# A change to a kernel

A Trainium2 kernel in raw Bass. Each change is traced through the code before it is run; then its result is given, and at the end why.

## The inputs

The reference program's inputs, by name, type and shape:

~~~text
x: float32 [32, 128, 128]
ctx_2048: float32 [32, 128, 256]
L0_attn_attn_mask: int32 [2, 256]
L0_attn_W_q: float32 [16, 128, 64]
L0_attn_W_k: float32 [16, 128, 64]
L0_attn_W_v: float32 [16, 128, 64]
L0_attn_W_o: float32 [16, 64, 128]
L0_attn_b_q: float32 [16, 64]
L0_attn_b_k: float32 [16, 64]
L0_attn_b_v: float32 [16, 64]
L0_attn_b_o: float32 [128]
L0_attn_ln_w: float32 [128]
L0_attn_ln_b: float32 [128]
L0_xattn_w_qkv: float32 [384, 128]
L0_xattn_w_proj: float32 [128, 128]
L0_xattn_b_proj: float32 [128]
L0_ffn_gate_w: float32 [8, 128]
L0_ffn_gate_proj_w: float32 [8, 256, 128]
L0_ffn_up_proj_w: float32 [8, 256, 128]
L0_ffn_down_proj_w: float32 [8, 128, 256]
~~~

## The kernel

This version passes the check below. Parts that the changes do not touch are left out, as marked.

~~~python
from contextlib import ExitStack
import concourse.bass as bass
from concourse import mybir
F32 = mybir.dt.float32
BF16 = mybir.dt.bfloat16
F16 = mybir.dt.float16
I32 = mybir.dt.int32
ALU = mybir.AluOpType
ACT = mybir.ActivationFunctionType
AX_X = mybir.AxisListType.X
P = 128
NB = 32
D = 128
H = 16
E1 = 64
PAIRS = H // 2
G1 = 4
HPG = H // G1
E2 = D // H
HALVES = 2
UNITS = 4
ROWS = 32
SHIFT = 16.0
X2_SCALE = 16.0
W2_SCALE = 16.0
QKV_SCALE = X2_SCALE * W2_SCALE
KEYS2 = 2 * P
NE = 8
HID = 256
HT = HID // P
TOPK = 2
TOKENS = NB * P
CAPACITY = int(1.25 * TOKENS / NE)
CB = 4
NC = NB // CB
EPS = 1e-5
X1_SCALE = 16.0
NORM_SCALE = 256.0
W_SCALE = 256.0
H_SCALE = 16.0
Z_SCALE = 4.0
MASKED = -3.0e38
def weight_banks(e):
    return ((0, 1), (2, 3))[e] if e < 2 else (6, 7)
def peel(body, b, steps):
    body(b, b % 2, lambda k: 0 <= b + k < NB, steps)
def run_batches(eng, first, last, body, steps, after={}):
    for b in range(first, 3):
        peel(body, b, steps)
        if b in after:
            after[b]()
    for b in range(3, last):
        peel(body, b, steps)
def run_joined(self_attention, cross_attention):
    for b, ahead in ((NB - 2, -2), (NB - 1, -1)):
        for g in range(G1):
            peel(self_attention, b, (g,))
            peel(cross_attention, ahead, (g,))
    peel(self_attention, NB, range(G1))
def unit_heads(u):
    return [(t, l) for t in (2 * (u // 2), 2 * (u // 2) + 1) for l in (2 * (u % 2), 2 * (u % 2) + 1)]
def back(b, parity, g, k, n):
    off, unit = divmod(g - k, n)
    return off, unit, (parity + off) % 2
def build(nc, x, ctx, W_q, W_k, W_v, W_o, b_q, b_k, b_v, b_o, ln_w, ln_b, w_qkv, w_proj, b_proj,
          gate_w, gate_proj_w, up_proj_w, down_proj_w, out):
    es = ExitStack()
    with es:
        def sb(name, shape, dt=F32):
            return es.enter_context(nc.sbuf_tensor(name, shape, dt))
        def sem(name):
            return es.enter_context(nc.semaphore(name))
# ... lines 73 to 77 left out
        ident = sb("ident", [P, P])
# ... lines 79 to 136 left out
        w2_hi = sb("w2_hi", [P, 3, P], F16)
        w2_lo = sb("w2_lo", [P, 3, P], F16)
# ... lines 139 to 141 left out
        k_sub = sb("k_sub", [P, 4, P], F16)
        q_part = sb("q_part", [P, 2, 4, P], F16)
        q_shifted = sb("q_shifted", [P, 2, 4, P], F16)
        kT2 = sb("kT2", [P, 3, 4, KEYS2], F16)
# ... lines 146 to 149 left out
        zT2 = sb("zT2", [P, P])
        rinv2 = sb("rinv2", [P, H])
        xn2 = sb("xn2", [P, D])
        xT2_hi = sb("xT2_hi", [P, P], F16)
        xT2_lo = sb("xT2_lo", [P, P], F16)
        xn3 = sb("xn3", [P, D])
        xT3 = sb("xT3", [P, P])
        logits = sb("logits", [P, NB, NE])
# ... lines 158 to 175 left out
        ps = [es.enter_context(nc.psum_tensor(f"ps{i}", [P, 512], F32)) for i in range(8)]
# ... lines 177 to 203 left out
        sa_residual = sem("sa_residual")
# ... lines 205 to 208 left out
        ca_xT_in_bank = sem("ca_xT_in_bank"); ca_xT_high = sem("ca_xT_high"); ca_xT_taken = sem("ca_xT_taken"); high_weights_ready = sem("high_weights_ready")
        ca_context_keys = sem("ca_context_keys"); ca_context_high = sem("ca_context_high")
        ca_keys_in_bank = sem("ca_keys_in_bank"); ca_keys_taken = sem("ca_keys_taken")
        ca_q_in_bank = sem("ca_q_in_bank"); ca_q_subgh = sem("ca_q_subgh"); ca_q_packed = sem("ca_q_packed")
        ca_k_in_bank = sem("ca_k_in_bank"); ca_k_subgh = sem("ca_k_subgh"); ca_k_packed = sem("ca_k_packed")
        ca_v_in_bank = sem("ca_v_in_bank"); ca_v_taken = sem("ca_v_taken")
# ... lines 215 to 220 left out
        ca_zT_in_bank = sem("ca_zT_in_bank"); ca_zT_taken = sem("ca_zT_taken")
# ... lines 222 to 224 left out
        ff_norm = sem("ff_norm"); ff_xT_in_bank = sem("ff_xT_in_bank"); ff_xT_taken = sem("ff_xT_taken")
        ff_x_high = sem("ff_x_high"); ff_x_split = sem("ff_x_split")
        logits_in_bank = sem("logits_in_bank"); logits_taken = sem("logits_taken")
# ... lines 228 to 237 left out
        def bcast(ap, n):
            return ap.unsqueeze(2).to_broadcast([ap.shape[0], ap.shape[1], n])
# ... lines 240 to 252 left out
            def context(b, parity, valid, steps):
                if valid(1):
                    n, np_ = b + 1, (parity + 1) % 2
                    if valid(0):
                        sp.wait_ge(context_loaded, 16 * n)
                    if valid(-1):
                        sp.wait_ge(ca_context_keys, n - 1)
                        sp.wait_ge(ca_context_values, n - 1)
                    sp.dma_start(ctx_row[:, np_, :], ctx[n, :, :]).then_inc(context_loaded, 16)
# ... lines 262 to 277 left out
        def _(pool):
# ... lines 279 to 333 left out
            def cross_attention(b, parity, valid, steps):
                for g in steps:
                    if g == 0 and valid(1):
                        n = b + 1
                        pool.wait_ge(context_loaded, 16 * n + 16)
                        if valid(-2):
                            pool.wait_ge(ca_values_applied, UNITS * (b - 2) + UNITS)
                        pool.sem_inc(alone)
                        nc.gpsimd.tensor_copy(va[:, n % 3, 0, :, 0:E2],
                                              ctx_row[:, n % 2, D:2 * D].rearrange("p (h e) -> p h e", e=E2)
                                              ).then_inc(ca_context_values, 1)
                    if g == 1 and valid(-3):
# ... lines 346 to 353 left out
                        if n > 0:
                            pool.wait_ge(ff_xT_in_bank, n)
                        nc.gpsimd.tensor_scalar(xn3[:, :], x_all[:, n, :], mv[:, 3, 0:1], rstd[:, 3:4],
                                                ALU.subtract, ALU.mult).then_inc(ff_norm, 1)
                    if g == 2 and valid(2):
                        n = b + 2
                        pool.wait_ge(ca_mean_var, n + 1)
                        pool.sem_inc(alone)
# ... lines 362 to 365 left out
                        if valid(1):
                            pool.wait_ge(ca_xT_in_bank, n)
                        nc.gpsimd.tensor_scalar(xn2[:, :], x_all[:, n, :], mv[:, 2, 0:1], rstd[:, 2:3],
                                                ALU.subtract, ALU.mult).then_inc(ca_norm, 1)
                    if g == 3 and valid(-3):
                        m = b - 3
                        pool.wait_ge(ff_xT_taken, m + 1)
                        pool.sem_inc(alone)
                        nc.gpsimd.tensor_copy(xnT_hi[:, m, :], xT3[:, :]).then_inc(ff_x_high, 1)
                        pool.wait_ge(ff_x_high, m + 1)
                        nc.gpsimd.tensor_tensor(xnT_lo[:, m, :], xT3[:, :], xnT_hi[:, m, :],
                                                ALU.subtract).then_inc(ff_x_split, 1)
                    if g == 3 and valid(2):
                        n = b + 2
                        pool.wait_ge(context_loaded, 16 * n + 16)
                        if valid(1):
                            pool.wait_ge(ca_keys_in_bank, n)
                        keys = ctx_row[:, n % 2, 0:D].rearrange("p (h e) -> p h e", e=E2)
                        pool.sem_inc(alone)
# ... lines 385 to 387 left out
                        nc.gpsimd.tensor_tensor(keys4[:, :, 1, :], keys, keys4[:, :, 0, :],
                                                ALU.subtract).then_inc(ca_context_keys, 1)
                    if g == 3 and valid(2):
                        n = b + 2
                        pool.wait_ge(ca_norm, n + 1)
                        nc.gpsimd.tensor_tensor(x_all[:, n, :], x_all[:, n, :], bp[:, :], ALU.add).then_inc(ca_bias_added, 1)
            def prepare():
                nc.gpsimd.memset(va[:, :, :, :, :], 0.0).then_inc(values_zeroed, 1)
                nc.gpsimd.memset(keys4[:, :, :, :], SHIFT)
                nc.gpsimd.memset(padded[:, :, :, :], 0.0)
                pool.wait_ge(values_zeroed, 1)
                nc.gpsimd.memset(va[:, :, :, :, E2:E2 + 1], 1.0).then_inc(values_zeroed, 1)
                pool.wait_ge(values_zeroed, 2)
                pool.wait_ge(row_biases_loaded, 32)
# ... lines 402 to 404 left out
            def split_weights(e):
                pool.wait_ge(weights_staged, e + 1)
                nc.gpsimd.tensor_tensor(w_lo[:, e, :, :], staged[:, e % 2, :, :], w_hi[:, e, :, :],
                                        ALU.subtract).then_inc(weights_split, 1)
            split_weights(0)
            split_weights(1)
            def experts(c, first):
                for e in range(NE):
                    t = NE * c + e
                    pool.wait_ge(hidden_high, HT * t + 1)
                    if not (first and e < 2):
                        pool.wait_ge(expert_output, t - 1)
                    nc.gpsimd.tensor_tensor(h_lo[:, e % 2, 0, :], hT[:, 0, :], h_hi[:, e % 2, 0, :],
                                            ALU.subtract).then_inc(hidden_low_first, 1)
                    if first and e + 2 < NE:
                        split_weights(e + 2)
# ... lines 421 to 424 left out
        def _(act):
# ... lines 426 to 436 left out
            def self_attention(b, parity, valid, steps):
                def copy_transposed(g):
                    off, u, _ = back(b, parity, g, 2, G1)
                    if valid(off):
                        act.wait_ge(sa_pT_in_bank, G1 * (b + off) + u + 1)
                        nc.scalar.copy(probsT[:, u, :], ps[6][:, :]).then_inc(sa_pT_taken, 1)
                def exponentials(u):
                    if valid(0):
                        act.wait_ge(sa_max, G1 * b + u + 1)
                        for i in range(HPG):
                            last = nc.scalar.activation(probs[:, u, i * P:(i + 1) * P],
                                                        ps[u][:, i * P:(i + 1) * P], ACT.Exp,
                                                        bias=nmax[:, u, i:i + 1])
                        last.then_inc(sa_exp, 1)
                for g in steps:
# ... lines 452 to 458 left out
                    if g == 2 and valid(-1):
# ... lines 460 to 462 left out
                        for half in range(HALVES):
                            act.wait_ge(sa_z_in_bank, HALVES * n + half + 1)
                            nc.scalar.activation(zT_hi[:, 4 * half:4 * half + 4, :], ps[half][:, :], ACT.Copy,
                                                 scale=Z_SCALE).then_inc(sa_z_high, 1)
                    if g == 2:
                        copy_transposed(2)
# ... lines 469 to 471 left out
                    if g == 3 and valid(1):
                        n, np_ = b + 1, (parity + 1) % 2
                        for half in range(2):
                            act.wait_ge(sa_projected, 6 * n + 5 + half)
                            nc.scalar.activation(v1[:, np_, 512 * half:512 * half + 512], ps[4 + half][:, :], ACT.Copy,
                                                 scale=1.0 / (X1_SCALE * W_SCALE)).then_inc(sa_v_taken, 1)
            def cross_attention(b, parity, valid, steps):
                near = 6 if valid(0) else 4
                for g in steps:
                    if g == 0 and valid(1):
                        n = b + 1
                        act.wait_ge(ca_q_in_bank, n + 1)
                        nc.scalar.activation(q_sub[:, :, :], ps[near][:, :], ACT.Identity,
                                             scale=low_q[:, 0:1]).then_inc(ca_q_subgh, 1)
                    if g == 0 and valid(-1):
                        n = b - 1
                        act.wait_ge(ca_shift_in_bank, n + 1)
                        nc.scalar.copy(q_shifted[:, n % 2, :, :], ps[5][:, :]).then_inc(ca_shifted, 1)
                    if g == 1 and valid(1):
                        n = b + 1
                        act.wait_ge(ca_k_in_bank, n + 1)
                        nc.scalar.activation(k_sub[:, :, :], ps[5][:, :], ACT.Identity, scale=low_k[:, 0:1],
                                             bias=k_bias[:, 0:1]).then_inc(ca_k_subgh, 1)
                    if g == 2 and valid(1):
                        n = b + 1
                        act.wait_ge(ca_keys_in_bank, n + 1)
                        nc.scalar.copy(kT2[:, n % 3, :, 0:P], ps[5][:, :].rearrange(
                            "p (t k) -> p t k", t=4)).then_inc(ca_keys_taken, 1)
                    if g == 3 and valid(1):
                        n = b + 1
                        act.wait_ge(ca_v_in_bank, n + 1)
                        nc.scalar.activation(va[:, n % 3, 1, :, 0:E2], ps[near][:, 0:P].rearrange(
                            "p (h e) -> p h e", e=E2), ACT.Copy, scale=1.0 / QKV_SCALE).then_inc(ca_v_taken, 1)
                    if g == 3 and valid(2):
                        act.wait_ge(ca_xT_in_bank, b + 3)
                        if valid(-3):
                            act.wait_ge(logits_in_bank, b - 2)
                        if valid(-2):
                            act.wait_ge(ca_zT_in_bank, b - 1)
                        nc.scalar.activation(xT2_hi[:, :], ps[7][:, 0:P], ACT.Copy, scale=X2_SCALE).then_inc(ca_xT_high, 1)
                    if valid(-1):
                        t = UNITS * (b - 1) + g
                        act.wait_ge(ca_scores_T, t + 1)
                        if t >= 2:
                            act.wait_ge(ca_values_applied, t - 1)
                        for a in range(2):
                            last = nc.scalar.activation(probsT[:, 2 * (t % 2) + a, :], ps[2 + a][:, :], ACT.Exp)
                        last.then_inc(ca_exp, 1)
                    if g == 0 and valid(-2):
                        n = b - 2
                        act.wait_ge(ca_values_applied, UNITS * n + UNITS)
                        nc.scalar.copy(z_aug, ps[4][:, :]).then_inc(ca_z_taken, 1)
            run_batches(act, -1, NB - 2, self_attention, range(G1))
            run_joined(self_attention, cross_attention)
# ... lines 526 to 528 left out
            def take_weights(e):
                act.wait_ge(weights_transposed, e + 1)
                if e >= 2:
                    act.wait_ge(weights_split, e - 1)
                for k, tiles in enumerate((slice(0, 2 * HT), slice(2 * HT, 3 * HT))):
                    bank = ps[weight_banks(e)[k]][:, 0:(tiles.stop - tiles.start) * P]
                    nc.scalar.activation(w_hi[:, e, tiles, :], bank, ACT.Copy, scale=W_SCALE)
                    last = nc.scalar.activation(staged[:, e % 2, tiles, :], bank, ACT.Copy, scale=W_SCALE)
                last.then_inc(weights_staged, 1)
            take_weights(0)
            take_weights(1)
            def experts(c, first):
                for e in range(NE):
                    for i in range(HT):
# ... lines 543 to 546 left out
                        nc.scalar.activation(silu[:, i, :], ps[i][:, :], ACT.Silu,
                                             scale=1.0 / (NORM_SCALE * W_SCALE)).then_inc(silu_ready, 1)
                    for i in range(HT):
                        n = HT * NE * c + HT * e + i
                        act.wait_ge(hidden_ready, n + 1)
                        if not (first and e < 2):
                            act.wait_ge(expert_output, NE * c + e - 1)
                        nc.scalar.copy(h_hi[:, e % 2, i, :], hT[:, i, :]).then_inc(hidden_high, 1)
                    if first and e + 2 < NE:
                        take_weights(e + 2)
# ... lines 557 to 560 left out
        def _(dve):
# ... lines 562 to 565 left out
                def maximum(u):
                    if valid(0):
                        dve.wait_ge(sa_scores, HALVES * b + u // 2 + 1)
                        nc.vector.reduce_max(nmax[:, u, :], ps[u][:, :].rearrange("p (h k) -> p h k", h=HPG),
                                             AX_X, negate=True).then_inc(sa_max, 1)
                def sums(off, u):
                    if valid(off):
                        t = G1 * (b + off) + u
                        dve.wait_ge(sa_exp, t + 1)
                        nc.vector.reduce_sum(rsum[:, u, :], probs[:, u, :].rearrange("p (h k) -> p h k", h=HPG),
                                             AX_X).then_inc(sa_sums, 1)
                        dve.wait_ge(sa_sums, t + 1)
                        nc.vector.reciprocal(rinv[:, u, :], rsum[:, u, :]).then_inc(sa_inverse_sums, 1)
# ... lines 579 to 639 left out
            def prepare():
                dve.wait_ge(biases_transposed, 1)
                nc.vector.tensor_scalar(bq[:, :], ps[1][:, 0:PAIRS], E1 ** -0.5, None, ALU.mult)
                nc.vector.tensor_copy(bk[:, :], ps[1][:, PAIRS:2 * PAIRS])
                nc.vector.tensor_copy(bv[:, :], ps[1][:, 2 * PAIRS:3 * PAIRS]).then_inc(biases_ready, 1)
                dve.wait_ge(biases_ready, 1)
                for i, w in enumerate((wq, wk, wv)):
                    dve.wait_ge(w1_high_ready, i + 1)
                    nc.vector.scalar_tensor_tensor(out=w1_lo[:, i, :, :], in0=w[:, :, :], scalar=W_SCALE,
                                                   in1=w1_hi[:, i, :, :], op0=ALU.mult,
                                                   op1=ALU.subtract).then_inc(w1_low_ready, 1)
            def prepare_cross():
# ... lines 652 to 661 left out
                for i, f in enumerate((E2 ** -0.5, 1.0, 1.0)):
                    nc.vector.scalar_tensor_tensor(out=w2_lo[:, i, :], in0=wqkvT[:, i, :], scalar=f * W2_SCALE,
                                                   in1=w2_hi[:, i, :], op0=ALU.mult,
                                                   op1=ALU.subtract).then_inc(high_weights_ready, 1)
                dve.wait_ge(high_weights_ready, 6)
                for wide, narrow, i in ((wqR_hi, w2_hi, 0), (wqR_lo, w2_lo, 0), (wkR_hi, w2_hi, 1), (wkR_lo, w2_lo, 1)):
# ... lines 668 to 673 left out
                nc.vector.scalar_tensor_tensor(out=wo_lo[:, :, :], in0=wo[:, :, :], scalar=W_SCALE, in1=wo_hi[:, :, :],
                                               op0=ALU.mult, op1=ALU.subtract).then_inc(wo_low_ready, 1)
                dve.wait_ge(bv_wo_summed, 1)
                dve.wait_ge(row_biases_loaded, 32)
# ... lines 678 to 687 left out
                dve.wait_ge(values_zeroed, 2)
            def pack(dst, part, bank):
                return nc.vector.scalar_tensor_tensor(out=dst, in0=bank, scalar=1.0 / QKV_SCALE, in1=part,
                                                      op0=ALU.mult, op1=ALU.add)
            def cross_attention(b, parity, valid, steps):
                near = 6 if valid(0) else 4
                for g in steps:
                    if g == 2 and valid(-2):
# ... lines 696 to 700 left out
                        nc.vector.tensor_tensor(zn[:, :, :], zq[:, :, 0:E2], bcast(rinv2[:, :], E2),
                                                ALU.mult).then_inc(ca_normalised, 1)
                    if g == 2 and valid(-3):
                        n = b - 3
                        dve.wait_ge(ff_xT_in_bank, n + 1)
                        if n > 0:
                            dve.wait_ge(ff_x_split, n)
                        nc.vector.tensor_copy(xT3[:, :], ps[7][:, 2 * P:3 * P]).then_inc(ff_xT_taken, 1)
                    if g == 3:
                        if valid(2):
                            dve.wait_ge(ca_xT_high, b + 3)
                        if valid(-3):
                            dve.wait_ge(logits_in_bank, b - 2)
                        if valid(-2):
                            dve.wait_ge(ca_zT_in_bank, b - 1)
                        if valid(2):
                            nc.vector.scalar_tensor_tensor(out=xT2_lo[:, :], in0=ps[7][:, 0:P], scalar=X2_SCALE,
                                                           in1=xT2_hi[:, :], op0=ALU.mult,
                                                           op1=ALU.subtract).then_inc(ca_xT_taken, 1)
                        if valid(-2):
                            nc.vector.tensor_copy(zT2[:, :], ps[7][:, P:2 * P]).then_inc(ca_zT_taken, 1)
                        if valid(-3):
                            nc.vector.tensor_copy(logits[:, b - 3, :], ps[7][:, 3 * P:3 * P + NE]).then_inc(logits_taken, 1)
                    if valid(0):
                        dve.wait_ge(ca_scores, UNITS * b + g + 1)
                        (t, l), *_ = unit_heads(g)
                        for a in range(2):
# ... lines 728 to 730 left out
                    if g == 0 and valid(1):
# ... lines 732 to 735 left out
                        pack(q_part[:, n % 2, :, :], q_sub[:, :, :],
                             ps[near][:, :].rearrange("p (t q) -> p t q", t=4)).then_inc(ca_q_packed, 1)
                    if g == 0 and valid(-3):
                        n = b - 3
                        dve.wait_ge(ca_output, n + 1)
                        dve.wait_ge(ca_bias_added, n + 1)
                        nc.vector.tensor_tensor(x_all[:, n, :], ps[7][:, P:2 * P], x_all[:, n, :],
                                                ALU.add).then_inc(ca_residual, 1)
                        dve.wait_ge(ca_residual, n + 1)
                        dve.sem_inc(alone)
                        nc.vector.bn_stats(bst[:, 3, :], x_all[:, n, :]).then_inc(ff_stats, 1)
# ... lines 747 to 753 left out
                        dve.wait_ge(ca_stats, n + 1)
                        dve.sem_inc(alone)
                        nc.vector.bn_aggr(mv[:, 2, :], bst[:, 2, :]).then_inc(ca_mean_var, 1)
                    if g == 1 and valid(1):
                        n = b + 1
                        dve.wait_ge(ca_k_subgh, n + 1)
                        pack(kT2[:, n % 3, :, P:KEYS2], k_sub[:, :, :],
                             ps[5][:, :].rearrange("p (t q) -> p t q", t=4)).then_inc(ca_k_packed, 1)
                    if g == 3 and valid(0):
                        dve.wait_ge(ca_max, UNITS * b + UNITS)
                        if valid(-1):
                            dve.wait_ge(ca_shift_in_bank, b)
# ... lines 766 to 768 left out
                        nc.vector.scalar_tensor_tensor(out=padded[:, :, :, 25], in0=nmax2[:, b % 2, :, :],
                                                       scalar=1.0 / SHIFT, in1=padded[:, :, :, 24], op0=ALU.mult,
                                                       op1=ALU.subtract).then_inc(ca_max_padded, 1)
            dve.wait_ge(x_first_loaded, 16)
            run_batches(dve, -2, NB - 2, self_attention, range(G1), {-2: prepare, -1: prepare_cross})
            dve.wait_ge(sa_residual, NB - 3)
            run_joined(self_attention, cross_attention)
            dve.wait_ge(sa_residual, NB)
            run_batches(dve, 0, NB + 3, cross_attention, range(UNITS))
            dve.wait_ge(logits_taken, NB)
            r_count = [0]
            def then(ins):
                r_count[0] += 1
                ins.then_inc(routing_step, 1)
                dve.wait_ge(routing_step, r_count[0])
            def over_e(ap):
                return ap.unsqueeze(2).to_broadcast([P, NB, NE])
            rev_b = rev[:, :].unsqueeze(1).to_broadcast([P, NB, NE])
            then(nc.vector.reduce_max(rt_a[:, :], logits[:, :, :], AX_X))
            nc.vector.tensor_tensor(gates[:, :, :], logits[:, :, :], over_e(rt_a[:, :]),
                                    ALU.subtract).then_inc(logits_shifted, 1)
            dve.wait_ge(gates_exp, 1)
            then(nc.vector.reduce_sum(rt_a[:, :], gates[:, :, :], AX_X))
# ... lines 792 to 828 left out
            def add_up(c, e, have_before):
                t = NE * c + e
                dve.wait_ge(expert_output, t + 1)
                if have_before:
                    dve.wait_ge(expert_added, t)
                for r in range(CB):
                    n = CB * c + r
                    last = nc.vector.scalar_tensor_tensor(out=x_all[:, n, :], in0=ps[4 + e % 2][:, r * P:(r + 1) * P],
                                                          scalar=comb[:, n, e:e + 1], in1=x_all[:, n, :],
                                                          op0=ALU.mult, op1=ALU.add)
                last.then_inc(expert_added, 1)
# ... lines 840 to 861 left out
        def _(pe):
            def mm(o, l, r, start=True, stop=True, **kw):
                return nc.tensor.matmul(o, l, r, start=start, stop=stop, **kw)
            def self_attention(b, parity, valid, steps):
                for g in steps:
# ... lines 867 to 914 left out
                    if g == 3 and valid(-1):
# ... lines 916 to 918 left out
                            pe.wait_ge(wo_low_ready, 1)
                        if valid(2):
                            pe.wait_ge(sa_xT_taken, b + 3)
                        if not valid(1):
                            pe.wait_ge(ca_xT_taken, 1 if valid(0) else 2)
                        for i in range(PAIRS):
                            for k, (z, w) in enumerate(((zT_hi, wo_hi), (zT_hi, wo_lo), (zT_lo, wo_hi))):
                                last = mm(ps[7][:, P:2 * P], z[:, i, :], w[:, i, :], i == 0 and k == 0,
# ... lines 927 to 953 left out
            def prepare():
                pe.wait_ge(biases_loaded, 48)
                pe.wait_ge(ln_ready, 1)
                for i in range(3):
                    last = nc.tensor.transpose(ps[1][:, PAIRS * i:PAIRS * (i + 1)], raw_b[:, i, :],
                                               ident[0:PAIRS, 0:PAIRS])
                last.then_inc(biases_transposed, 1)
            def prepare_cross():
                pe.wait_ge(raw_s_loaded, 16 * 3)
                for i in range(4):
                    last = nc.tensor.transpose(ps[3][:, i * P:(i + 1) * P], raw_s[:, i, :], ident[:, :])
                last.then_inc(raw_s_transposed, 1)
                nc.tensor.transpose(ps[6][:, P:P + NE], raw_s[0:NE, 4, :], ident[0:NE, 0:NE]).then_inc(raw_s_transposed, 1)
                pe.wait_ge(bv_wide_ready, 1)
                pe.wait_ge(wo_loaded, 32)
                for i in range(PAIRS):
                    last = mm(ps[6][:, 0:P], bv_wide[:, i * P:(i + 1) * P], wo[:, i, :], i == 0, i == PAIRS - 1)
                last.then_inc(bv_wo_summed, 1)
            def apply_values(n, u):
                pe.wait_ge(ca_exp, UNITS * n + u + 1)
                if u == 0:
                    pe.wait_ge(ca_context_values, n + 1)
                    pe.wait_ge(ca_v_taken, n + 1)
                    if n > 0:
                        pe.wait_ge(ca_z_taken, n)
                buf = 2 * ((UNITS * n + u) % 2)
                for t in (2 * (u // 2), 2 * (u // 2) + 1):
                    for k in range(2):
                        for a in range(2):
                            l = 2 * (u % 2) + a
                            last = mm(ps[4][ROWS * l:ROWS * l + ROWS, t * P:(t + 1) * P], va[:, n % 3, k, 4 * t + l, :],
                                      probsT[:, buf + a, (2 * (t % 2) + k) * P:(2 * (t % 2) + k + 1) * P],
                                      k == 0, k == 1)
                last.then_inc(ca_values_applied, 1)
            def transposed_scores(n, g):
                t = UNITS * n + g
                if g == 0:
                    pe.wait_ge(ca_shifted, n + 1)
                if t > 0:
                    pe.wait_ge(ca_exp, t)
                for t4 in (2 * (g // 2), 2 * (g // 2) + 1):
                    for k in range(2):
                        for a in range(2):
                            l = 2 * (g % 2) + a
                            r = slice(ROWS * l, ROWS * l + ROWS)
                            at = (2 * (t4 % 2) + k) * P
                            last = mm(ps[2 + a][:, at:at + P], kT2[r, n % 3, t4, k * P:(k + 1) * P],
                                      q_shifted[r, n % 2, t4, :])
                last.then_inc(ca_scores_T, 1)
            def scores(b, g):
                if g == 0:
                    pe.wait_ge(ca_keys_taken, b + 1)
                    pe.wait_ge(ca_k_packed, b + 1)
                    pe.wait_ge(ca_q_packed, b + 1)
                if g > 0 or b > 0:
                    pe.wait_ge(ca_max, UNITS * b + g)
                for i, (t, l) in enumerate(unit_heads(g)):
                    r = slice(ROWS * l, ROWS * l + ROWS)
                    last = mm(ps[i % 2][:, (i // 2) * KEYS2:(i // 2 + 1) * KEYS2], q_part[r, b % 2, t, :],
                              kT2[r, b % 3, t, :])
                last.then_inc(ca_scores, 1)
            def cross_attention(b, parity, valid, steps):
                n = b + 1
                near = 6 if valid(0) else 4
                for g in steps:
                    if g == 0 and valid(1):
                        pe.wait_ge(ca_xT_taken, n + 1)
                        if valid(0):
                            pe.wait_ge(ca_v_taken, b + 1)
                        else:
                            pe.wait_ge(sa_v_taken, 2 * NB)
                        for t in range(4):
                            for k, (w, xs) in enumerate(((wqR_hi, xT2_hi), (wqR_hi, xT2_lo), (wqR_lo, xT2_hi))):
                                last = mm(ps[near][:, t * P:(t + 1) * P], w[:, t, :, :, :].rearrange("p l a e -> p (l a e)"),
                                          xs[:, :], k == 0, k == 2)
                        last.then_inc(ca_q_in_bank, 1)
                    if g == 0 and valid(-1):
                        pe.wait_ge(ca_max_padded, b)
                        if valid(0):
                            pe.wait_ge(ca_keys_taken, b + 1)
                        for t in range(4):
                            mm(ps[5][:, t * P:(t + 1) * P], padded[:, t, :, :].rearrange("p l c -> p (l c)"),
# ... lines 1036 to 1039 left out
                    if g == 0 and valid(-3):
                        pe.wait_ge(ca_zT_taken, b - 2)
                        if valid(-4):
                            pe.wait_ge(logits_taken, b - 3)
                        if valid(1):
                            pe.wait_ge(ca_xT_taken, n + 1)
                        mm(ps[7][:, P:2 * P], zT2[:, :], wprojT[:, :]).then_inc(ca_output, 1)
                    if g == 1 and valid(1):
                        if valid(-1):
                            pe.wait_ge(ca_shifted, b)
                        elif valid(0):
                            pe.wait_ge(ca_keys_taken, b + 1)
                        else:
                            pe.wait_ge(sa_v_taken, 2 * NB)
                        for t in range(4):
                            for k, (w, xs) in enumerate(((wkR_hi, xT2_hi), (wkR_hi, xT2_lo), (wkR_lo, xT2_hi))):
                                last = mm(ps[5][:, t * P:(t + 1) * P], w[:, t, :, :, :].rearrange("p l a e -> p (l a e)"),
                                          xs[:, :], k == 0, k == 2)
                        last.then_inc(ca_k_in_bank, 1)
                    if g == 2 and valid(-2):
                        pe.wait_ge(ca_z_taken, b - 1)
                        if valid(1):
                            pe.wait_ge(ca_q_packed, n + 1)
                        for t in range(4):
                            last = nc.tensor.transpose(ps[6][:, t * P:(t + 1) * P], z_aug[:, t * P:(t + 1) * P], ident[:, :])
                        last.then_inc(ca_zq_in_bank, 1)
                    if g == 2 and valid(1):
                        pe.wait_ge(ca_context_keys, n + 1)
                        pe.wait_ge(ca_k_packed, n + 1)
                        for t in range(4):
                            last = mm(ps[5][:, t * P:(t + 1) * P],
                                      keys4[:, 4 * t:4 * t + 4, :, :].rearrange("p l a e -> p (l a e)"), ident_h[:, :])
                        last.then_inc(ca_keys_in_bank, 1)
                    if g == 2 and valid(-3):
                        pe.wait_ge(ff_norm, b - 2)
                        pe.wait_ge(ca_residual, b - 2)
                        nc.tensor.transpose(ps[7][:, 2 * P:3 * P], xn3[:, :], ident[:, :]).then_inc(ff_xT_in_bank, 1)
                    if g == 3 and valid(1):
                        if valid(-2):
                            pe.wait_ge(ca_normalised, b - 1)
                        else:
                            pe.wait_ge(ca_q_packed, n + 1)
                        for k, (xs, w) in enumerate(((xT2_hi, w2_hi), (xT2_hi, w2_lo), (xT2_lo, w2_hi))):
                            last = mm(ps[near][:, 0:P], xs[:, :], w[:, 2, :], k == 0, k == 2)
                        last.then_inc(ca_v_in_bank, 1)
                    if g == 3:
                        if valid(-3):
                            pe.wait_ge(ff_xT_taken, b - 2)
                        if valid(2):
                            pe.wait_ge(ca_norm, b + 3)
                            if not valid(0):
                                pe.wait_ge(sa_residual, NB + b)
                            if valid(1):
                                pe.wait_ge(ca_xT_taken, n + 1)
                            nc.tensor.transpose(ps[7][:, 0:P], xn2[:, :], ident[:, :]).then_inc(ca_xT_in_bank, 1)
                        if valid(-3):
                            mm(ps[7][:, 3 * P:3 * P + NE], xT3[:, :], gateT[:, :]).then_inc(logits_in_bank, 1)
                        if valid(-2):
                            pe.wait_ge(ca_normalised, b - 1)
                            nc.tensor.transpose(ps[7][:, P:2 * P], zn[:, :, :].rearrange("p h e -> p (h e)"),
                                                ident[:, :]).then_inc(ca_zT_in_bank, 1)
                    if valid(0):
                        scores(b, g)
                    if g == 0 and valid(-2):
                        apply_values(b - 2, UNITS - 1)
                    if valid(-1):
                        transposed_scores(b - 1, g)
                        if g > 0:
                            apply_values(b - 1, g - 1)
            pe.wait_ge(const_ready, 9)
            pe.wait_ge(ln_loaded, 32)
            nc.tensor.transpose(ps[1][:, 0:2], raw_ln[:, :], ident[0:2, 0:2]).then_inc(ln_transposed, 1)
            run_batches(pe, -2, NB - 2, self_attention, range(G1), {-2: prepare, -1: prepare_cross})
            run_joined(self_attention, cross_attention)
            pe.wait_ge(sa_residual, NB)
            pe.wait_ge(sa_z_taken, HALVES * NB)
            run_batches(pe, 0, NB + 3, cross_attention, range(UNITS))
            pe.wait_ge(raw_experts_loaded, 48)
            pe.wait_ge(logits_taken, NB)
            def transpose_weights(e):
                if e == 2:
# ... lines 1121 to 1134 left out
            pe.wait_ge(ff_x_split, NB)
            mm(ps[6][:, :], upto[:, :], chosen_b[:, :]).then_inc(counts_in_bank, 1)
            mm(ps[7][:, :], ones_b[:, :], chosen_b[:, :]).then_inc(counts_in_bank, 1)
            def down(c, e, wait_bank):
                t = NE * c + e
# ... lines 1140 to 1177 left out
_INS = ["x", "ctx_2048", "L0_attn_W_q", "L0_attn_W_k", "L0_attn_W_v", "L0_attn_W_o", "L0_attn_b_q", "L0_attn_b_k",
        "L0_attn_b_v", "L0_attn_b_o", "L0_attn_ln_w", "L0_attn_ln_b", "L0_xattn_w_qkv", "L0_xattn_w_proj",
        "L0_xattn_b_proj", "L0_ffn_gate_w", "L0_ffn_gate_proj_w", "L0_ffn_up_proj_w", "L0_ffn_down_proj_w"]
def kernel(**inputs):
# ... lines 1182 to 1186 left out
    for name in _INS:
        a = np.ascontiguousarray(inputs[name])
        arrays[f"in_{name}"] = a
        args.append(nc.dram_tensor(f"in_{name}", a.shape, mybir.dt.from_np(a.dtype), kind="ExternalInput").ap())
    args.append(nc.dram_tensor("out_x", (NB, P, D), F32, kind="ExternalOutput").ap())
# ... lines 1192 to 1194 left out
~~~

## The check

Each version is built for the chip and then run in the instruction-level simulator with its race detector on. The run must end, and the outputs must be finite and agree with the reference within bounds. A version can fail by a data race, a semaphore race, a deadlock, NaN or inf, wrong values, a read of memory that it has not written, or a refusal by the build. The simulator fills memory that was never written with NaN and refuses most reads of bytes that still belong to an earlier tile. The race detector takes semaphore waits and drains, with what follows from them, as order. Queue order serves between TensorE's matmuls and transposes, except in the row-tile case below; on another engine it does not order a compute instruction's write after an earlier compute instruction's read, whatever the distance. It also counts as data races, when nothing orders them, two engines on one PSUM bank and 32-partition quadrant, reads included; two matmuls from different row tiles of one tiling mode into one bank and quadrant; and two Pool instructions in which different Q7 cores both read or both write the same 16 partitions, the cores being counted from each operand's start partition. A wait on an engine's compute instruction covers its earlier compute instructions. Most reads of SBUF or PSUM bytes last written under another tensor's name are refused, padding included.

## Change 1, to the kernel above

~~~diff
--- before.py
+++ after.py
@@ -150,8 +150,8 @@
         zT2 = sb("zT2", [P, P])
         rinv2 = sb("rinv2", [P, H])
         xn2 = sb("xn2", [P, D])
-        xT2_hi = sb("xT2_hi", [P, P], F16)
-        xT2_lo = sb("xT2_lo", [P, P], F16)
+        xT2_hi = sb("xT2_hi", [P, 2, P], F16)
+        xT2_lo = sb("xT2_lo", [P, 2, P], F16)
         xn3 = sb("xn3", [P, D])
         xT3 = sb("xT3", [P, P])
         logits = sb("logits", [P, NB, NE])
@@ -355,7 +355,7 @@
                             pool.wait_ge(ff_xT_in_bank, n)
                         nc.gpsimd.tensor_scalar(xn3[:, :], x_all[:, n, :], mv[:, 3, 0:1], rstd[:, 3:4],
                                                 ALU.subtract, ALU.mult).then_inc(ff_norm, 1)
-                    if g == 2 and valid(2):
+                    if g == 1 and valid(2):
                         n = b + 2
                         pool.wait_ge(ca_mean_var, n + 1)
                         pool.sem_inc(alone)
@@ -492,23 +492,16 @@
                         act.wait_ge(ca_k_in_bank, n + 1)
                         nc.scalar.activation(k_sub[:, :, :], ps[5][:, :], ACT.Identity, scale=low_k[:, 0:1],
                                              bias=k_bias[:, 0:1]).then_inc(ca_k_subgh, 1)
-                    if g == 2 and valid(1):
-                        n = b + 1
-                        act.wait_ge(ca_keys_in_bank, n + 1)
-                        nc.scalar.copy(kT2[:, n % 3, :, 0:P], ps[5][:, :].rearrange(
-                            "p (t k) -> p t k", t=4)).then_inc(ca_keys_taken, 1)
                     if g == 3 and valid(1):
                         n = b + 1
                         act.wait_ge(ca_v_in_bank, n + 1)
                         nc.scalar.activation(va[:, n % 3, 1, :, 0:E2], ps[near][:, 0:P].rearrange(
                             "p (h e) -> p h e", e=E2), ACT.Copy, scale=1.0 / QKV_SCALE).then_inc(ca_v_taken, 1)
-                    if g == 3 and valid(2):
-                        act.wait_ge(ca_xT_in_bank, b + 3)
-                        if valid(-3):
-                            act.wait_ge(logits_in_bank, b - 2)
-                        if valid(-2):
-                            act.wait_ge(ca_zT_in_bank, b - 1)
-                        nc.scalar.activation(xT2_hi[:, :], ps[7][:, 0:P], ACT.Copy, scale=X2_SCALE).then_inc(ca_xT_high, 1)
+                    if g == 3 and valid(1):
+                        n = b + 1
+                        act.wait_ge(ca_keys_in_bank, n + 1)
+                        nc.scalar.copy(kT2[:, n % 3, :, 0:P], ps[5][:, :].rearrange(
+                            "p (t k) -> p t k", t=4)).then_inc(ca_keys_taken, 1)
                     if valid(-1):
                         t = UNITS * (b - 1) + g
                         act.wait_ge(ca_scores_T, t + 1)
@@ -517,6 +510,11 @@
                         for a in range(2):
                             last = nc.scalar.activation(probsT[:, 2 * (t % 2) + a, :], ps[2 + a][:, :], ACT.Exp)
                         last.then_inc(ca_exp, 1)
+                    if g == 2 and valid(2):
+                        act.wait_ge(ca_xT_in_bank, b + 3)
+                        if valid(-3):
+                            act.wait_ge(ff_xT_taken, b - 2)
+                        nc.scalar.activation(xT2_hi[:, parity, :], ps[7][:, 0:P], ACT.Copy, scale=X2_SCALE).then_inc(ca_xT_high, 1)
                     if g == 0 and valid(-2):
                         n = b - 2
                         act.wait_ge(ca_values_applied, UNITS * n + UNITS)
@@ -703,24 +701,16 @@
                     if g == 2 and valid(-3):
                         n = b - 3
                         dve.wait_ge(ff_xT_in_bank, n + 1)
+                        if valid(2):
+                            dve.wait_ge(ca_xT_in_bank, b + 3)
                         if n > 0:
                             dve.wait_ge(ff_x_split, n)
                         nc.vector.tensor_copy(xT3[:, :], ps[7][:, 2 * P:3 * P]).then_inc(ff_xT_taken, 1)
-                    if g == 3:
-                        if valid(2):
-                            dve.wait_ge(ca_xT_high, b + 3)
-                        if valid(-3):
-                            dve.wait_ge(logits_in_bank, b - 2)
-                        if valid(-2):
-                            dve.wait_ge(ca_zT_in_bank, b - 1)
-                        if valid(2):
-                            nc.vector.scalar_tensor_tensor(out=xT2_lo[:, :], in0=ps[7][:, 0:P], scalar=X2_SCALE,
-                                                           in1=xT2_hi[:, :], op0=ALU.mult,
-                                                           op1=ALU.subtract).then_inc(ca_xT_taken, 1)
-                        if valid(-2):
-                            nc.vector.tensor_copy(zT2[:, :], ps[7][:, P:2 * P]).then_inc(ca_zT_taken, 1)
-                        if valid(-3):
-                            nc.vector.tensor_copy(logits[:, b - 3, :], ps[7][:, 3 * P:3 * P + NE]).then_inc(logits_taken, 1)
+                    if g == 1 and valid(1):
+                        n = b + 1
+                        dve.wait_ge(ca_k_subgh, n + 1)
+                        pack(kT2[:, n % 3, :, P:KEYS2], k_sub[:, :, :],
+                             ps[5][:, :].rearrange("p (t q) -> p t q", t=4)).then_inc(ca_k_packed, 1)
                     if valid(0):
                         dve.wait_ge(ca_scores, UNITS * b + g + 1)
                         (t, l), *_ = unit_heads(g)
@@ -754,11 +744,6 @@
                         dve.wait_ge(ca_stats, n + 1)
                         dve.sem_inc(alone)
                         nc.vector.bn_aggr(mv[:, 2, :], bst[:, 2, :]).then_inc(ca_mean_var, 1)
-                    if g == 1 and valid(1):
-                        n = b + 1
-                        dve.wait_ge(ca_k_subgh, n + 1)
-                        pack(kT2[:, n % 3, :, P:KEYS2], k_sub[:, :, :],
-                             ps[5][:, :].rearrange("p (t q) -> p t q", t=4)).then_inc(ca_k_packed, 1)
                     if g == 3 and valid(0):
                         dve.wait_ge(ca_max, UNITS * b + UNITS)
                         if valid(-1):
@@ -769,6 +754,19 @@
                         nc.vector.scalar_tensor_tensor(out=padded[:, :, :, 25], in0=nmax2[:, b % 2, :, :],
                                                        scalar=1.0 / SHIFT, in1=padded[:, :, :, 24], op0=ALU.mult,
                                                        op1=ALU.subtract).then_inc(ca_max_padded, 1)
+                    if g == 2 and valid(2):
+                        dve.wait_ge(ca_xT_high, b + 3)
+                        nc.vector.scalar_tensor_tensor(out=xT2_lo[:, parity, :], in0=ps[7][:, 0:P], scalar=X2_SCALE,
+                                                       in1=xT2_hi[:, parity, :], op0=ALU.mult,
+                                                       op1=ALU.subtract).then_inc(ca_xT_taken, 1)
+                    if g == 3:
+                        if valid(-3):
+                            dve.wait_ge(logits_in_bank, b - 2)
+                        if valid(-2):
+                            dve.wait_ge(ca_zT_in_bank, b - 1)
+                            nc.vector.tensor_copy(zT2[:, :], ps[7][:, P:2 * P]).then_inc(ca_zT_taken, 1)
+                        if valid(-3):
+                            nc.vector.tensor_copy(logits[:, b - 3, :], ps[7][:, 3 * P:3 * P + NE]).then_inc(logits_taken, 1)
             dve.wait_ge(x_first_loaded, 16)
             run_batches(dve, -2, NB - 2, self_attention, range(G1), {-2: prepare, -1: prepare_cross})
             dve.wait_ge(sa_residual, NB - 3)
@@ -919,8 +917,8 @@
                             pe.wait_ge(wo_low_ready, 1)
                         if valid(2):
                             pe.wait_ge(sa_xT_taken, b + 3)
-                        if not valid(1):
-                            pe.wait_ge(ca_xT_taken, 1 if valid(0) else 2)
+                        if not valid(2):
+                            pe.wait_ge(ca_xT_taken, 1 if valid(1) else 2)
                         for i in range(PAIRS):
                             for k, (z, w) in enumerate(((zT_hi, wo_hi), (zT_hi, wo_lo), (zT_lo, wo_hi))):
                                 last = mm(ps[7][:, P:2 * P], z[:, i, :], w[:, i, :], i == 0 and k == 0,
@@ -1025,7 +1023,7 @@
                         for t in range(4):
                             for k, (w, xs) in enumerate(((wqR_hi, xT2_hi), (wqR_hi, xT2_lo), (wqR_lo, xT2_hi))):
                                 last = mm(ps[near][:, t * P:(t + 1) * P], w[:, t, :, :, :].rearrange("p l a e -> p (l a e)"),
-                                          xs[:, :], k == 0, k == 2)
+                                          xs[:, n % 2, :], k == 0, k == 2)
                         last.then_inc(ca_q_in_bank, 1)
                     if g == 0 and valid(-1):
                         pe.wait_ge(ca_max_padded, b)
@@ -1054,7 +1052,7 @@
                         for t in range(4):
                             for k, (w, xs) in enumerate(((wkR_hi, xT2_hi), (wkR_hi, xT2_lo), (wkR_lo, xT2_hi))):
                                 last = mm(ps[5][:, t * P:(t + 1) * P], w[:, t, :, :, :].rearrange("p l a e -> p (l a e)"),
-                                          xs[:, :], k == 0, k == 2)
+                                          xs[:, n % 2, :], k == 0, k == 2)
                         last.then_inc(ca_k_in_bank, 1)
                     if g == 2 and valid(-2):
                         pe.wait_ge(ca_z_taken, b - 1)
@@ -1063,49 +1061,49 @@
                         for t in range(4):
                             last = nc.tensor.transpose(ps[6][:, t * P:(t + 1) * P], z_aug[:, t * P:(t + 1) * P], ident[:, :])
                         last.then_inc(ca_zq_in_bank, 1)
-                    if g == 2 and valid(1):
+                    if g == 2 and valid(-3):
+                        pe.wait_ge(ff_norm, b - 2)
+                        pe.wait_ge(ca_residual, b - 2)
+                        nc.tensor.transpose(ps[7][:, 2 * P:3 * P], xn3[:, :], ident[:, :]).then_inc(ff_xT_in_bank, 1)
+                    if g == 2 and valid(2):
+                        pe.wait_ge(ca_norm, b + 3)
+                        if not valid(0):
+                            pe.wait_ge(sa_residual, NB + b - 1)
+                        nc.tensor.transpose(ps[7][:, 0:P], xn2[:, :], ident[:, :]).then_inc(ca_xT_in_bank, 1)
+                    if g == 3 and valid(1):
+                        if valid(-2):
+                            pe.wait_ge(ca_normalised, b - 1)
+                        else:
+                            pe.wait_ge(ca_q_packed, n + 1)
+                        for k, (xs, w) in enumerate(((xT2_hi, w2_hi), (xT2_hi, w2_lo), (xT2_lo, w2_hi))):
+                            last = mm(ps[near][:, 0:P], xs[:, n % 2, :], w[:, 2, :], k == 0, k == 2)
+                        last.then_inc(ca_v_in_bank, 1)
+                    if g == 3 and valid(1):
                         pe.wait_ge(ca_context_keys, n + 1)
                         pe.wait_ge(ca_k_packed, n + 1)
                         for t in range(4):
                             last = mm(ps[5][:, t * P:(t + 1) * P],
                                       keys4[:, 4 * t:4 * t + 4, :, :].rearrange("p l a e -> p (l a e)"), ident_h[:, :])
                         last.then_inc(ca_keys_in_bank, 1)
-                    if g == 2 and valid(-3):
-                        pe.wait_ge(ff_norm, b - 2)
-                        pe.wait_ge(ca_residual, b - 2)
-                        nc.tensor.transpose(ps[7][:, 2 * P:3 * P], xn3[:, :], ident[:, :]).then_inc(ff_xT_in_bank, 1)
-                    if g == 3 and valid(1):
-                        if valid(-2):
-                            pe.wait_ge(ca_normalised, b - 1)
-                        else:
-                            pe.wait_ge(ca_q_packed, n + 1)
-                        for k, (xs, w) in enumerate(((xT2_hi, w2_hi), (xT2_hi, w2_lo), (xT2_lo, w2_hi))):
-                            last = mm(ps[near][:, 0:P], xs[:, :], w[:, 2, :], k == 0, k == 2)
-                        last.then_inc(ca_v_in_bank, 1)
+                    if valid(0):
+                        scores(b, g)
+                    if g == 0 and valid(-2):
+                        apply_values(b - 2, UNITS - 1)
+                    if valid(-1):
+                        transposed_scores(b - 1, g)
                     if g == 3:
                         if valid(-3):
                             pe.wait_ge(ff_xT_taken, b - 2)
                         if valid(2):
-                            pe.wait_ge(ca_norm, b + 3)
-                            if not valid(0):
-                                pe.wait_ge(sa_residual, NB + b)
-                            if valid(1):
-                                pe.wait_ge(ca_xT_taken, n + 1)
-                            nc.tensor.transpose(ps[7][:, 0:P], xn2[:, :], ident[:, :]).then_inc(ca_xT_in_bank, 1)
+                            pe.wait_ge(ca_xT_taken, b + 3)
                         if valid(-3):
                             mm(ps[7][:, 3 * P:3 * P + NE], xT3[:, :], gateT[:, :]).then_inc(logits_in_bank, 1)
                         if valid(-2):
                             pe.wait_ge(ca_normalised, b - 1)
                             nc.tensor.transpose(ps[7][:, P:2 * P], zn[:, :, :].rearrange("p h e -> p (h e)"),
                                                 ident[:, :]).then_inc(ca_zT_in_bank, 1)
-                    if valid(0):
-                        scores(b, g)
-                    if g == 0 and valid(-2):
-                        apply_values(b - 2, UNITS - 1)
-                    if valid(-1):
-                        transposed_scores(b - 1, g)
-                        if g > 0:
-                            apply_values(b - 1, g - 1)
+                    if valid(-1) and g > 0:
+                        apply_values(b - 1, g - 1)
             pe.wait_ge(const_ready, 9)
             pe.wait_ge(ln_loaded, 32)
             nc.tensor.transpose(ps[1][:, 0:2], raw_ln[:, :], ident[0:2, 0:2]).then_inc(ln_transposed, 1)
~~~

### Trace

1. The hunks in order.
 - `xT2_hi` and `xT2_lo` become `[P, 2, P]`, 256 bytes more per partition each.
 - Pool: the `xn2` normalisation moves from g=2 to g=1.
 - ACT: the keys copy (bank 5) moves from g=2 to g=3, after the V copy. The `xT2_hi` copy (bank 7) moves to g=2, after the exponentials, into slot `parity`, with `ff_xT_taken` as its guard.
 - DVE: the `xT3` copy gains a wait on `ca_xT_in_bank`. The key pack moves ahead of the maxima. `xT2_lo` moves to the end of g=2, and the zT and logits copies to the end of g=3.
 - PE self-attention: the `ca_xT_taken` guard before the bank 7 projection starts one batch earlier.
 - PE cross: Q, K and V read slot `n % 2`. The xn2 transpose moves to g=2 and the keys matmuls to g=3. Logits and zT now follow the scores, and `apply_values` comes last.

2. Slots. The writers run at batch b for n=b+2, with `parity` = b%2 = n%2. The readers run at batch b with n=b+1 and use `n % 2`.
 - b=-2 writes slot 0, and b=-1 reads slot 0 for n=0 while it writes slot 1.
 - b=29 writes slot 1 for n=31, and b=30 reads slot 1.
 The indices agree. Every printed use has three dimensions, and each slice is again `[P, P]`.

3. Is slot b%2 overwritten while still being read? Its old content is batch b, read by PE at batch b-1 (Q at g=0, K at g=1, V at g=3). ACT writes it after `act.wait_ge(ca_xT_in_bank, b + 3)`, whose increment sits on a PE transpose at b, g=2, later than all of them. DVE's old read of `xT2_hi` in that slot is covered by PE's `ca_xT_taken` wait at b-2, g=3. The `xT2_lo` write follows `ca_xT_high`, hence the same transpose. The new content reaches Q through `pe.wait_ge(ca_xT_taken, n + 1)`.

4. Bank 7 at a middle trip, b=10. The Trainium skill says that even two reads by different engines collide in one bank and quadrant.
 - g=0: PE waits `ca_zT_taken` 8, `logits_taken` 7 and `ca_xT_taken` 12, then writes the output. DVE reads it and raises `ca_residual` to 8.
 - g=2: PE waits `ca_residual` 8, then transposes xn3 and xn2. DVE copies `xT3` after `ff_xT_in_bank` 8 and `ca_xT_in_bank` 13, so after both writes. ACT reads columns 0:P after `ff_xT_taken` 8. DVE reads them after `ca_xT_high` 13.
 - g=3: PE waits `ff_xT_taken` 8 and `ca_xT_taken` 13, writes logits, then zT. DVE waits for both before it reads either.
 Each change of engine has a wait.

5. Bank 7 where a guard is absent. At b=2, g=2 there is no `ca_residual` wait. The last users were the transpose of n=3 and its readers at b=1, g=2, and PE waited `ca_xT_taken` 4 at b=1, g=3. At b=3, g=0 the output waits `ca_zT_taken` 1. At b=30 and b=31, `valid(2)` is false and ACT does not read. The last `ca_xT_taken`, 32, was awaited at b=29, g=3. At b=34 only logits remain, guarded by `ff_xT_taken` 32.

6. Joined phase, on bank 7. Cross b=-2, g=2 waits `sa_residual` 29 and follows self(30, 2). Is an earlier self-attention access left open? DVE's own `dve.wait_ge(sa_residual, NB - 3)` before the joined phase shows that 29 is raised by work queued earlier, so the wait is satisfiable and the projection of batch 28 has been read. Self(29, 3) waited `sa_xT_taken` 32, so the x transposes are read too. Self(30, 3) then projects batch 29 after `ca_xT_taken` 1, from cross -2, g=2. Cross -1, g=2 waits `sa_residual` 30, the reader of that projection. Self(31, 3) waits `ca_xT_taken` 2, and self(32, 3) waits 2 again. `pe.wait_ge(sa_residual, NB)` precedes cross b=0. Unseen self-attention lines might also use bank 7, but nothing printed puts such a use at self(30, 0..2).

7. Does the new wait in DVE's `xT3` copy close a cycle? `ca_xT_in_bank` b+3 needs `ca_norm` b+3 (Pool, g=1), which needs `ca_mean_var` b+3 from DVE. The `g` condition of that statistics block lies in left-out lines between a g=0 and a g=1 block. With g=0 or g=1 it precedes the g=2 copy. With g=2 it would follow the copy and lock up. No printed line shows g=2, and the Pool move to g=1 fits an earlier one, so this stays a small reserve.

8. The rest of the cycle check at b=10.
 - PE g=2: zq needs `ca_z_taken` 9 from ACT g=0. xn3 needs `ff_norm` 8 from Pool g=1. scores(10, 2) need `ca_max` 42 from DVE g=1. transposed_scores(9, 2) need `ca_exp` 38 from ACT g=1.
 - ACT g=2: exp t=38 needs `ca_scores_T` 39, just issued, and `ca_values_applied` 37 from PE g=1. Then comes the high part.
 - PE g=3: V needs `ca_normalised` 9 and keys need `ca_k_packed` 12. scores need `ca_max` 43, issued on DVE before its `ca_xT_high` wait. transposed_scores need `ca_exp` 39. Only then comes `ca_xT_taken` 13.
 - `apply_values(9, 2)` is last, and ACT's exp t=39 needs only `ca_values_applied` 38, from g=2.
 No circle among the printed lines.

9. Order on ACT at g=3: V copy, then keys copy; PE issues V, then keys, before anything that needs them. DVE g=1 waits `ca_k_subgh` ahead of the maxima; ACT g=1 starts with it, and PE's K matmuls precede scores(b, 1). This closes.

10. Bank 5. K is written at g=1 after `ca_shifted` b, read by ACT, then by DVE after `ca_k_subgh`. Keys are written at g=3 after `ca_k_packed` n+1 and read by ACT. The shift at the next g=0 waits `ca_keys_taken` b+1. At b=0, g=1 the branch waits `ca_keys_taken` 1. At b=-1 keys go in at g=3 and ACT takes them. `k_sub` is rewritten only after the next `ca_k_in_bank`, which follows PE's `ca_k_packed` wait.

11. `kT2` slot (b+1)%3 last held batch b-2, read by transposed_scores through batch b-1. Both writers wait on PE work from batch b. scores(b+1, 0) waits for both halves.

12. Pool. `xn2` for n is written after `ca_xT_in_bank` n, raised at b-1, g=2, so the previous transpose has read it. At b=-2 no wait is needed. Pool g=3 for `keys4` waits `ca_keys_in_bank` b+2, raised at PE g=3. PE's keys need `ca_context_keys` b+2, from Pool b-1. No circle. The bias addition still waits `ca_norm`.

13. `zT2` and `xT3`. The DVE write of `zT2` at g=3 waits `ca_zT_in_bank`, later on PE than the output matmul that read the old value. The `xT3` write waits `ff_xT_in_bank`, after the last logits matmul, and `ff_x_split` for Pool. Row tiles: the regrouped transposes and logits contract all 128 rows into bank 7, so scores and transposed scores keep their own banks, 0 to 3.

14. Weighing. No fault was found in the printed lines. The riskiest new access is ACT's bank 7 read at g=2 beside DVE's `xT3` copy. It is closed by `act.wait_ge(ff_xT_taken, b - 2)` together with `dve.wait_ge(ca_xT_in_bank, b + 3)`. The remaining doubt is the unseen place of the statistics block and of self-attention's bank 7 uses. The forecast is a pass.

Verdict before the run: it passes the check (chance of passing: 85 in 100).

### Result

The version passed the check. It also gave the right result on a Trainium2 chip.

## Why change 1 passed

A near version failed with a data race:

~~~text
PsumBankConflict: PSUM bank conflict (core 0): PE WRITE(ps7) and the earlier DVE READ(ps7) both use PSUM bank 7, partitions 0-31, and nothing orders them: the earlier instruction is DVE instruction #849 and engine PE is only synchronized with DVE instructions through #843.
Prior Instruction I-6937 : DVE TensorCopy wait:S[ff_xT_in_bank]>=1 out=[dt.float32@xT3_set:[[128, 128], [1, 128]]] in=[dt.float32@ps7_set+256:[[512, 128], [1, 128]]]  update:S[ff_xT_taken]++1
[cut]
~~~

From that version to this one:

~~~diff
--- before.py
+++ after.py
@@ -513,4 +513,6 @@
                     if g == 2 and valid(2):
                         act.wait_ge(ca_xT_in_bank, b + 3)
+                        if valid(-3):
+                            act.wait_ge(ff_xT_taken, b - 2)
                         nc.scalar.activation(xT2_hi[:, parity, :], ps[7][:, 0:P], ACT.Copy, scale=X2_SCALE).then_inc(ca_xT_high, 1)
                     if g == 0 and valid(-2):
@@ -700,4 +702,6 @@
                         n = b - 3
                         dve.wait_ge(ff_xT_in_bank, n + 1)
+                        if valid(2):
+                            dve.wait_ge(ca_xT_in_bank, b + 3)
                         if n > 0:
                             dve.wait_ge(ff_x_split, n)
~~~

The tightest place is bank 7 in g=2. PE now issues two transposes into `ps7` there: xn3 into columns `2 * P:3 * P`, then xn2 into `0:P`. DVE copies the first to `xT3` and ACT reads the second.

Of PE's semaphores the copy used to wait only for `ff_xT_in_bank`, which the first transpose raises, so it could run beside the second. The near version shows this at b=3: the DVE copy with `wait:S[ff_xT_in_bank]>=1` conflicts with a PE write to bank 7. That write is likely the xn2 transpose; the message does not name it. Here `dve.wait_ge(ca_xT_in_bank, b + 3)`, 6 at b=3, holds the copy until both transposes are done.

That alone would leave ACT's read of `0:P` and DVE's copy free to start together. `act.wait_ge(ff_xT_taken, b - 2)` puts ACT after DVE; removing only this line was not run. DVE's own `0:P` read follows `ca_xT_high`.

The deciding rule is that two engines may not be on one bank and quadrant at once, even at other columns, reads included. The check and the Trainium skill's PSUM page both state it. In the kernel before the change, the xn2 transpose stood in g=3 behind `pe.wait_ge(ff_xT_taken, b - 2)`.

The trace in hindsight. Step 4 decided it, and step 14 named both closing waits.

Step 5, "At b=34 only logits remain", is false: bank 7 there also takes the output matmul at g=0 (`ca_zT_taken` 32, `logits_taken` 31) and the xn3 transpose at g=2 (`ca_residual` 32).

Step 8, "needs only `ca_values_applied` 38", holds for that semaphore; exp t=39 also waits `ca_scores_T` 40, which PE issues before that tail.

Step 10, "the shift at the next g=0 waits `ca_keys_taken` b+1": with b as the trip that writes K, as that step has it, the value is b+2.

Step 7 rested on left-out lines for the statistics block, and step 6 partly on unseen self-attention uses of bank 7. The pass shows no deadlock and no reported conflict from either.

To carry over. When a second TensorE write is moved into a bank just behind one that another engine reads, check that the reader waits for the later write or the later write for the reader, and that two engines reading different columns of that bank are ordered against each other.
